# Hybrid layer: two attentions with gated, expert-mixed feed-forward blocks

A Trainium2 kernel in raw Bass, and a series of changes to it. Each change is traced through the code, then its result is given.

The layer runs two attentions and a feed-forward routine `ffn`, which handles B = 4 batches of 1024 rows and can first project an attention's output into `t["x"]`. In `ffn` the vector engine normalizes rows, forms the gate `g` and mixes eight experts' weights into `mw1`, `mw2` and `mb1`; the tensor engine mixes their output biases in `psG`, and the vector engine copies them to `mb2`. The scalar engine copies transposed data out of `psT` and applies Sqrt, Relu and the gelu activation. The tensor engine does all transposes and matmuls, sharing `psT` and `psG` among several steps and alternating the two `psU` buffers. In `ffn` each engine has its own unrolled loop over batches, and named semaphores that only grow, with thresholds computed from the batch index, order the engines and the sync engine's DMAs.

## The inputs

The reference program's inputs, by name, type and shape:

~~~text
L0_attn_a_x: float32 [4, 1024, 128]
L0_attn_a_w_qkv: float32 [128, 384]
L0_attn_a_w_proj: float32 [128, 128]
L0_attn_a_b_proj: float32 [128]
L0_attn_b_norm_g: float32 [128]
L0_attn_b_norm_b: float32 [128]
L0_attn_b_Wq: float32 [128, 1024]
L0_attn_b_Wkv: float32 [128, 2048]
L0_attn_b_q_scale: float32 [64]
L0_attn_b_k_scale: float32 [64]
L0_attn_b_null_kv: float32 [16, 4, 64]
L0_attn_b_Wout: float32 [1024, 128]
L0_ffn_gate_w1: float32 [128, 128]
L0_ffn_gate_b1: float32 [128]
L0_ffn_gate_w2: float32 [8, 128]
L0_ffn_gate_b2: float32 [8]
L0_ffn_W1: float32 [512, 128]
L0_ffn_b1: float32 [512]
L0_ffn_W2: float32 [128, 512]
L0_ffn_b2: float32 [128]
L0_ffn_TW1: float32 [8, 512, 128]
L0_ffn_Tb1: float32 [8, 512]
L0_ffn_TW2: float32 [8, 128, 512]
L0_ffn_Tb2: float32 [8, 128]
~~~

## The kernel

This version passes the check below. Parts that the changes do not touch are left out, as marked.

~~~python
from contextlib import ExitStack
import concourse.bass as bass
from concourse import mybir
F32 = mybir.dt.float32
F16 = mybir.dt.float16
BF16 = mybir.dt.bfloat16
ALU = mybir.AluOpType
ACT = mybir.ActivationFunctionType
AX = mybir.AxisListType
ds = bass.ds
P = 128
B, L, D = 4, 1024, 128
NT = L // P
HA, DA = 16, 8
HB, DB = 16, 64
NNULL = 2
FF, NE = 512, 8
FB = FF // P
EPS = 1e-5
A_QK = 6 * DA
A_M = A_QK
A_POS = A_M + 3
A_KPOS = A_POS + 3 * NT
A_ROWS = A_KPOS + 3 * NT
A_SPLIT_Q = [0, 0, 0, 1, 1, 2]
A_SPLIT_K = [0, 1, 2, 0, 1, 0]
def project_a(nc, t, d):
    with ExitStack() as c:
        def sb(n, s, dt): return c.enter_context(nc.sbuf_tensor(n, s, dt))
        def ps(n, s, dt): return c.enter_context(nc.psum_tensor(n, s, dt))
        def sem(n): return c.enter_context(nc.semaphore(n))
# ... lines 32 to 54 left out
        def _(sp):
            sp.dma_start(x[:], d["x_sorted"].rearrange("b (t p) e -> p b t e", p=P)).then_inc(loaded, 16)
            sp.dma_start(wqkv[:], d["w_qkv"]).then_inc(weights, 16)
            sp.dma_start(t["identf"][:], d["identf"]).then_inc(weights, 16)
            with sp.Fori(0, B) as b:
                for i in range(2):
                    sp.wait_ge(parts_ready, 2 * b + i + 1)
                    sp.dma_start(d["parts"][ds(b * 2 + i, 1), :, :, :].rearrange("o s p q -> p (o s) q"),
                                 parts[:, i, :, :]).then_inc(stored, 16)
                sp.wait_ge(stored, 32 * b + 32)
                sp.sem_inc(pad, 1)
            sp.wait_ge(weights, 32)
        @block.vector
        def _(dve):
            v = nc.vector
            v.memset(t["v_a"][:, :, :, DA:DA + 1], 1.0)
            dve.wait_ge(loaded, 16)
            n_step = 3 + 2 * 4
            with dve.Fori(0, B) as b:
                for i in range(NT):
                    s = v.bn_stats(stats[:, i, :], x[:, ds(b, 1), i, :].rearrange("p o e -> p (o e)"))
                s.then_inc(step, 1)
                dve.wait_ge(step, n_step * b + 1)
                dve.sem_inc(pad, 1)
                for i in range(NT):
                    s = v.bn_aggr(mv[:, i, :], stats[:, i, :])
                s.then_inc(step, 1)
                dve.wait_ge(step, n_step * b + 2)
                v.tensor_scalar(var[:], mv[:, :, 1], EPS, None, ALU.add).then_inc(var_ready, 1)
                dve.wait_ge(std_ready, b + 1)
                v.reciprocal(rstd[:], std[:]).then_inc(step, 1)
                dve.wait_ge(step, n_step * b + 3)
                for i in range(NT):
                    s = v.tensor_scalar(xn[:, i, :], x[:, ds(b, 1), i, :].rearrange("p o e -> p (o e)"),
                                        mv[:, i, 0:1], rstd[:, i:i + 1], ALU.subtract, ALU.mult)
                s.then_inc(xn_ready, 1)
                for i in range(2):
                    at = n_step * b + 3 + 4 * i
                    dve.wait_ge(full_ready, 2 * b + i + 1)
                    v.tensor_copy(parts[:, i, 0, :], full[:, i, :]).then_inc(step, 1)
                    dve.wait_ge(step, at + 1)
                    v.tensor_tensor(rest[:, i, :], full[:, i, :], parts[:, i, 0, :], ALU.subtract).then_inc(step, 1)
                    dve.wait_ge(step, at + 2)
                    v.tensor_copy(parts[:, i, 1, :], rest[:, i, :]).then_inc(step, 1)
                    dve.wait_ge(step, at + 3)
                    v.tensor_tensor(parts[:, i, 2, :], rest[:, i, :], parts[:, i, 1, :],
                                    ALU.subtract).then_inc(step, 1)
                    dve.wait_ge(step, at + 4)
                    v.tensor_copy(rest[:, i, 0:1], full[:, i, 0:1]).then_inc(parts_ready, 1)
                dve.wait_ge(stored, 32 * b + 32)
                dve.sem_inc(pad, 1)
        @block.scalar
        def _(act):
            a = nc.scalar
            with act.Fori(0, B) as b:
                act.wait_ge(var_ready, b + 1)
                a.activation(std[:], var[:], ACT.Sqrt).then_inc(std_ready, 1)
                act.wait_ge(psT_ready, b + 1)
                a.activation(xnT[:], psT[:], ACT.Copy).then_inc(xnT_ready, 1)
                act.wait_ge(qk_ready, 2 * b + 1)
                a.activation(full[:, 0, :], psQK[0][:], ACT.Copy, scale=float(DA) ** -0.5).then_inc(full_ready, 1)
                act.wait_ge(qk_ready, 2 * b + 2)
                a.activation(full[:, 1, :], psQK[1][:], ACT.Copy).then_inc(full_ready, 1)
                act.wait_ge(v_ready, b + 1)
                a.activation(t["v_a"][:, :, ds(b * HA, HA), 0:DA],
                             psV[:].rearrange("p (t h e) -> p t h e", t=NT, e=DA), ACT.Copy).then_inc(v_copied, 1)
        @block.tensor
        def _(pe):
            m = nc.tensor
            pe.wait_ge(weights, 32)
            with pe.Fori(0, B) as b:
                pe.wait_ge(xn_ready, b + 1)
# ... lines 127 to 142 left out
    def __init__(self, sem, base):
        self.sem, self.base, self.n = sem, base, 0
# ... lines 145 to 148 left out
FFN_LOADS = {"gate": ("gw1", "gb1", "gw2", "gb2row", "gb2col", "tb2", "b2", "ones"),
             "up": ("w1", "tb1", "b1", "tw1"), "down": ("w2", "tw2")}
def ffn_tiles(nc, c, name, project):
    def sb(n, s, dt): return c.enter_context(nc.sbuf_tensor(f"{name}_{n}", s, dt))
# ... lines 153 to 180 left out
def ffn(nc, t, d, to, name, project):
    with ExitStack() as c:
        def sb(n, s, dt): return c.enter_context(nc.sbuf_tensor(f"{name}_{n}", s, dt))
        def ps(n, s, dt): return c.enter_context(nc.psum_tensor(f"{name}_{n}", s, dt))
# ... lines 185 to 201 left out
        mb2 = [sb(f"mb2{i}", [P, D], F32) for i in range(2)]
        u = sb("u", [P, 2, FB, 512], F32)
        psT = ps("psT", [P, L], F32)
        psG = ps("psG", [P, L], F32)
        psU = [ps(f"psU{i}", [P, 512], F32) for i in range(2)]
        psD = [ps(f"psD{i}", [P, 512], F32) for i in range(2)]
        s = {n: c.enter_context(nc.semaphore(f"{name}_{n}")) for n in (
            "opart oT_turned oT_copied projected x_in var_ready std_ready xn_ready xn_turned xnT_copied gated relu "
            "hwide g_summed gcol_summed g_ready gcol_ready mb2_summed mw1_ready mb1_ready mw2_ready mb2_ready "
            "up gelu down x_done step stored proj_loaded x_loaded gate_loaded up_loaded down_loaded").split()}
        def loaded(engine, what):
            count = {"proj": 2, "x": 1 + B}.get(what) or len(FFN_LOADS[what])
            if project or what not in ("proj", "x"):
                engine.wait_ge(s[what + "_loaded"], 16 * count)
        with nc.Block() as block:
            @block.vector
            def _(dve):
                v = nc.vector
                st = Steps(s["step"], 0)
                def run(ins):
                    dve.wait_ge(s["step"], st.after(ins))
                def x_of(b):
                    return t["x"][:, b, :, :]
                def split_out(b):
                    o = t["o_a"][:, :, b * HA:(b + 1) * HA, :].rearrange("p t h e -> p t (h e)")
                    if b:
                        dve.wait_ge(s["oT_turned"], b)
                    run(v.tensor_copy(opart[:, 0, :, :], o))
                    run(v.tensor_tensor(orest[:], o, opart[:, 0, :, :], ALU.subtract))
                    run(v.tensor_copy(opart[:, 1, :, :], orest[:]))
                    v.tensor_tensor(opart[:, 2, :, :], orest[:], opart[:, 1, :, :], ALU.subtract).then_inc(s["opart"], 1)
                    loaded(dve, "x")
                    run(v.tensor_tensor(x_of(b), x_of(b), t["bproj"][:].unsqueeze(1).broadcast_to([P, NT, D]), ALU.add))
                def normalize(b):
                    if project:
                        dve.wait_ge(s["projected"], b + 1)
                        v.tensor_tensor(x_of(b), x_of(b), psG[:].rearrange("p (t e) -> p t e", e=D), ALU.add)\
                         .then_inc(s["x_in"], 1)
                        dve.wait_ge(s["x_in"], b + 1)
                    for i in range(NT):
                        ins = v.bn_stats(stats[:, i, :], t["x"][:, b, i, :])
# ... lines 243 to 255 left out
                    dve.wait_ge(s["xn_ready"], b + 1)
                def gate(b):
                    dve.wait_ge(s["relu"], 2 * b + 2)
                    run(v.tensor_tensor(hmean[:], hsum[:, 0:1], hsum[:, 1:2], ALU.add))
                    v.tensor_scalar(hwide[:], hmean[:].broadcast_to([P, P]), 1.0 / L, None, ALU.mult)\
                     .then_inc(s["hwide"], 1)
                    dve.wait_ge(s["g_summed"], b + 1)
                    v.tensor_tensor(g[:], psG[:, 0:NE], t["gb2row"][:], ALU.add).then_inc(s["g_ready"], 1)
                    dve.wait_ge(s["g_ready"], b + 1)
                def mix(dst, src, base, ready):
                    for e in range(NE):
                        ins = v.scalar_tensor_tensor(out=dst[:], in0=src[:, e, :], scalar=g[:, e:e + 1],
                                                     in1=(base if e == 0 else dst)[:], op0=ALU.mult, op1=ALU.add)
                        if e < NE - 1:
                            run(ins)
                    ins.then_inc(ready, 1)
                def weights_up(b):
                    if b >= 2:
                        dve.wait_ge(s["down"], 2 * b - 2)
                    mix(mw1[b % 2], t["tw1"], t["w1"], s["mw1_ready"])
                    dve.wait_ge(s["mb2_summed"], b + 1)
                    v.tensor_copy(mb2[b % 2][:], psG[:, 0:D]).then_inc(s["mb2_ready"], 1)
                    run(v.tensor_tensor(gb[:], t["tb1"][:], g[:].unsqueeze(1).broadcast_to([P, FB, NE]), ALU.mult))
                    run(v.tensor_reduce(mb1[b % 2][:], gb[:], AX.X, ALU.add))
                    v.tensor_tensor(mb1[b % 2][:], mb1[b % 2][:], t["b1"][:], ALU.add).then_inc(s["mb1_ready"], 1)
                def weights_down(b):
                    mix(mw2[b % 2], t["tw2"], t["w2"], s["mw2_ready"])
                    dve.wait_ge(s["mb2_ready"], b + 1)
                    run(v.tensor_tensor(x_of(b), x_of(b), mb2[b % 2][:].unsqueeze(1).broadcast_to([P, NT, D]), ALU.add))
                def add_down(b, j):
                    xh = t["x"][:, b, j * 4:j * 4 + 4, :]
                    dve.wait_ge(s["down"], 2 * b + j + 1)
                    v.tensor_tensor(xh, xh, psD[j][:].rearrange("p (t e) -> p t e", e=D), ALU.add).then_inc(s["x_done"], 1)
                def ready(b):
                    gate(b)
                    if project and b + 1 < B:
                        split_out(b + 1)
                    if b == 0:
                        loaded(dve, "up")
                    weights_up(b)
                    if b == 0:
                        loaded(dve, "down")
                    if project:
                        weights_down(b)
                    if b + 1 < B:
                        normalize(b + 1)
                    if not project:
                        weights_down(b)
                if project:
                    split_out(0)
                normalize(0)
                loaded(dve, "gate")
                ready(0)
                for b in range(B):
                    if b + 1 < B:
                        ready(b + 1)
                    add_down(b, 0)
                    add_down(b, 1)
            @block.scalar
            def _(act):
                a = nc.scalar
                def copy_out(b):
                    act.wait_ge(s["oT_turned"], b + 1)
                    if b:
                        act.wait_ge(s["projected"], b)
                    a.activation(oT[:], psT[:], ACT.Copy).then_inc(s["oT_copied"], 1)
                def root(b):
                    act.wait_ge(s["var_ready"], b + 1)
                    a.activation(std[:], var[:], ACT.Sqrt).then_inc(s["std_ready"], 1)
                def copy_xn(b):
                    act.wait_ge(s["xn_turned"], b + 1)
                    if b >= 2:
                        act.wait_ge(s["up"], 8 * b - 8)
                    a.activation(xnT[b % 2][:], psT[:], ACT.Copy).then_inc(s["xnT_copied"], 1)
                def gate(b):
                    for j in range(2):
                        act.wait_ge(s["gated"], 2 * b + j + 1)
                        if b or j:
                            act.wait_ge(s["relu"], 2 * b + j)
                        if b and j == 0:
                            act.wait_ge(s["hwide"], b)
                        a.activation(hrelu[:], psG[:, j * 512:j * 512 + 512], ACT.Relu, bias=t["gb1"][:, 0:1],
                                     accum_out=hsum[:, j:j + 1]).then_inc(s["relu"], 1)
                def gates(b):
                    act.wait_ge(s["gcol_summed"], b + 1)
                    a.activation(gcol[:], psG[0:NE, 512:512 + P], ACT.Identity, bias=t["gb2col"][:, 0:1])\
                     .then_inc(s["gcol_ready"], 1)
                def gelu(b, j):
                    if j == 0:
                        act.wait_ge(s["mb1_ready"], b + 1)
                    if b:
                        act.wait_ge(s["down"], 2 * b - 1 + j)
                    for f in range(FB):
                        act.wait_ge(s["up"], 8 * b + 4 * j + f + 1)
                        a.activation(u[:, j, f, :], psU[f % 2][:], ACT.Gelu_apprx_tanh, bias=mb1[b % 2][:, f:f + 1])\
                         .then_inc(s["gelu"], 1)
                def prepare(b):
                    if b < B:
                        if project:
                            copy_out(b)
                        root(b)
                prepare(0)
                copy_xn(0)
                loaded(act, "gate")
                gate(0)
                gates(0)
                prepare(1)
                for b in range(B):
                    gelu(b, 0)
                    if b + 1 < B:
                        copy_xn(b + 1)
                        gate(b + 1)
                    gelu(b, 1)
                    if b + 1 < B:
                        gates(b + 1)
                    prepare(b + 2)
            @block.tensor
            def _(pe):
                m = nc.tensor
                def turn_out(b):
                    pe.wait_ge(s["opart"], b + 1)
                    if b:
                        pe.wait_ge(s["xnT_copied"], b)
                    for j in range(2):
                        for i in range(NT):
                            for k in range(3):
                                ins = m.matmul(psT[:, j * 512:j * 512 + 512], opart[:, k, i, :],
                                               t["perm"][:, i, j * 512:j * 512 + 512],
                                               start=(i == k == 0), stop=(i == NT - 1 and k == 2))
                    ins.then_inc(s["oT_turned"], 1)
                def project_out(b):
                    pe.wait_ge(s["oT_copied"], b + 1)
                    if b:
                        pe.wait_ge(s["mb2_ready"], b)
                    for i in range(NT):
                        ins = m.matmul(psG[:, i * P:(i + 1) * P], oT[:, i * P:(i + 1) * P], t["wproj"][:],
                                       start=True, stop=True)
                    ins.then_inc(s["projected"], 1)
                def turn_xn(b):
                    pe.wait_ge(s["xn_ready"], b + 1)
                    if project:
                        pe.wait_ge(s["oT_copied"], b + 1)
                    elif b:
                        pe.wait_ge(s["xnT_copied"], b)
                    for i in range(NT):
                        ins = m.transpose(psT[:, i * P:(i + 1) * P], xn[:, i, :], t["identf"][:])
                    ins.then_inc(s["xn_turned"], 1)
                def gate(b):
                    pe.wait_ge(s["xnT_copied"], b + 1)
                    if project:
                        pe.wait_ge(s["x_in"], b + 1)
                    if b:
                        pe.wait_ge(s["mb2_ready"], b)
                        pe.wait_ge(s["gcol_ready"], b)
                    for j in range(2):
                        m.matmul(psG[:, j * 512:j * 512 + 512], t["gw1"][:], xnT[b % 2][:, j * 512:j * 512 + 512],
                                 start=True, stop=True).then_inc(s["gated"], 1)
                def gates(b):
                    pe.wait_ge(s["relu"], 2 * b + 2)
                    pe.wait_ge(s["hwide"], b + 1)
                    m.matmul(psG[:, 0:NE], hwide[:], t["gw2"][:], start=True, stop=True).then_inc(s["g_summed"], 1)
                    m.matmul(psG[0:NE, 512:512 + P], t["gw2"][:], hwide[:], start=True, stop=True)\
                     .then_inc(s["gcol_summed"], 1)
                    pe.wait_ge(s["gcol_ready"], b + 1)
                    pe.wait_ge(s["g_ready"], b + 1)
                    m.matmul(psG[:, 0:D], gcol[:], t["tb2"][:], start=True, stop=False)
                    m.matmul(psG[:, 0:D], t["ones"][0:1, :], t["b2"][:], start=False, stop=True)\
                     .then_inc(s["mb2_summed"], 1)
                def up(b, j):
                    if j == 0:
                        pe.wait_ge(s["mw1_ready"], b + 1)
                    for f in range(FB):
                        n = 8 * b + 4 * j + f
                        if n >= 2:
                            pe.wait_ge(s["gelu"], n - 1)
                        m.matmul(psU[f % 2][:], mw1[b % 2][:, f * P:(f + 1) * P], xnT[b % 2][:, j * 512:j * 512 + 512],
                                 start=True, stop=True).then_inc(s["up"], 1)
                def down(b, j):
                    pe.wait_ge(s["gelu"], 8 * b + 4 * j + 4)
                    if j == 0:
                        pe.wait_ge(s["mw2_ready"], b + 1)
                    if b:
                        pe.wait_ge(s["x_done"], 2 * b - 1 + j)
                    for i in range(4):
                        for f in range(FB):
                            ins = m.matmul(psD[j][:, i * P:(i + 1) * P], u[:, j, f, i * P:(i + 1) * P],
                                           mw2[b % 2][:, f * P:(f + 1) * P], start=(f == 0), stop=(f == FB - 1))
                    ins.then_inc(s["down"], 1)
                def prepare(b):
                    if project and b < B:
                        turn_out(b)
                        project_out(b)
                loaded(pe, "proj")
                prepare(0)
                turn_xn(0)
                loaded(pe, "gate")
                gate(0)
                gates(0)
                prepare(1)
                for b in range(B):
                    up(b, 0)
                    if b + 1 < B:
                        turn_xn(b + 1)
                        gate(b + 1)
                    up(b, 1)
                    if b + 1 < B:
                        gates(b + 1)
                    if project and b + 2 < B:
                        turn_out(b + 2)
                    down(b, 0)
                    if project and b + 2 < B:
                        project_out(b + 2)
                    down(b, 1)
            @block.sync
            def _(sp):
                if project:
                    for n in ("perm", "wproj"):
                        sp.dma_start(t[n][:], d[n]).then_inc(s["proj_loaded"], 16)
                    sp.dma_start(t["bproj"][:], d["bproj"].broadcast_to([P, D])).then_inc(s["x_loaded"], 16)
                    for b in range(B):
                        sp.dma_start(t["x"][:, b], d["x"][b].rearrange("(t p) e -> p t e", p=P)).then_inc(s["x_loaded"], 16)
                for what, names in FFN_LOADS.items():
                    for n in names:
                        of = d[n].broadcast_to([P, NE]) if n == "gb2row" else d[n]
                        sp.dma_start(t[n][:], of).then_inc(s[what + "_loaded"], 16)
                for b in range(B):
                    sp.wait_ge(s["x_done"], 2 * b + 2)
                    sp.dma_start(to[b].rearrange("(t p) e -> p t e", p=P), t["x"][:, b, :, :]).then_inc(s["stored"], 16)
                sp.wait_ge(s["stored"], 16 * B)
def attend_a(nc, t, d, g):
    NPAIR = HA
    NLOAD = 12 * 16
    NCONST = 4
    AHEAD = 6
    LAST = NT - 1 - AHEAD // 2
    TURN = LAST + 2
    VW = 32
# ... lines 493 to 510 left out
    def use_of_turn(p):
        return (2 * NT, 0) if p == 0 else use(p - 1, TURN, "turn")
    with ExitStack() as c:
        def sb(n, s, dt): return c.enter_context(nc.sbuf_tensor(n, s, dt))
        def ps(n, s, dt): return c.enter_context(nc.psum_tensor(n, s, dt))
        def sem(n): return c.enter_context(nc.semaphore(n))
# ... lines 517 to 535 left out
        def _(sp):
            def load(b):
                for i in range(6):
                    for side, to, of in ((0, q, A_SPLIT_Q[i]), (1, k, A_SPLIT_K[i])):
                        src = d["parts"][ds(g * 4 + b * 2 + side, 1), of, :, :].rearrange("o (h e) q -> e (o h) q", e=DA)
                        sp.dma_start(to[i * DA:(i + 1) * DA, b * HA:(b + 1) * HA, :], src).then_inc(loaded, 16)
            load(0)
            sp.dma_start(k[A_M:A_ROWS], d["a_krows"].unsqueeze(1).broadcast_to([A_ROWS - A_M, 2 * HA, L]))\
# ... lines 544 to 547 left out
            sp.dma_start(t["identb"][:], d["identb"]).then_inc(consts, 16)
            sp.wait_ge(loaded, NLOAD)
            load(1)
            for p in range(NPAIR):
# ... lines 552 to 555 left out
                sp.wait_ge(m_loaded, 48 * p + 48)
            sp.wait_ge(loaded, 2 * NLOAD)
        @block.gpsimd
        def _(pool):
# ... lines 560 to 603 left out
        def _(dve):
            v = nc.vector
            def maximum(p, tile, r, which):
# ... lines 607 to 609 left out
                v.tensor_reduce(mx[:, tile:tile + 1], psM[which][:], AX.X, ALU.max,
                                negate=True).then_inc(use_done, 1)
            def split(p, r):
                dve.wait_ge(use_done, r + 1)
                v.tensor_copy(mparts[:, 0, :], mx[:]).then_inc(m_split, 1)
                dve.wait_ge(m_split, 4 * p + 1)
                v.tensor_tensor(mrest[:], mx[:], mparts[:, 0, :], ALU.subtract).then_inc(m_split, 1)
                dve.wait_ge(m_split, 4 * p + 2)
                v.tensor_copy(mparts[:, 1, :], mrest[:]).then_inc(m_split, 1)
                dve.wait_ge(m_split, 4 * p + 3)
                v.tensor_tensor(mparts[:, 2, :], mrest[:], mparts[:, 1, :], ALU.subtract).then_inc(m_split, 1)
            def take_turned(p):
# ... lines 622 to 625 left out
                v.tensor_copy(mT[:], psM[which][0:3 * 2 * NT, 0:P // 2].bitcast(BF16)).then_inc(use_done, 1)
            def normalize(i, r, which):
                o = psM[which][:, 0:4 * P].rearrange("p (c g e) -> p c g e", c=NT // 2, e=VW)
                dve.wait_ge(use_ready, r + 1)
                v.reciprocal(rsum[:], o[:, :, :, DA]).then_inc(inverted, 1)
                dve.wait_ge(inverted, 2 * i + 1)
                for h in range(2):
                    to = t["o_a"][:, :, ds(g * 2 * HA + i * 2 + h, 1), :].rearrange("p (f c) o e -> p f c (o e)", f=2)
                    s = v.tensor_tensor(to, o[:, :, 2 * h:2 * h + 2, 0:DA].rearrange("p c f e -> p f c e"),
                                        rsum[:, :, 2 * h:2 * h + 2].rearrange("p c f -> p f c").unsqueeze(3)
                                        .broadcast_to([P, 2, NT // 2, DA]), ALU.mult)
                    s.then_inc(use_done if h else inverted, 1)
                dve.wait_ge(use_done, r + 1)
            def pair(i, odd):
# ... lines 640 to 663 left out
        def _(pe):
# ... lines 665 to 680 left out
            def max_scores(p, tile, r, which):
                if tile == 0:
                    pe.wait_ge(loaded, NLOAD * (p // (HA // 2) + 1))
                if r >= 2:
                    pe.wait_ge(use_done, r - 1)
# ... lines 686 to 691 left out
            def turn_max(p):
# ... lines 693 to 695 left out
                mm.transpose(psM[which][:, 0:P // 2].bitcast(BF16),
                             mparts[:].rearrange("p s t -> p (s t)"), t["identb"][:]).then_inc(use_ready, 1)
            def turn_out(i, r, which):
                pe.wait_ge(oT_ready, i + 1)
                pe.wait_ge(use_done, r - 1)
                for qc in range(NT // 2):
                    s = mm.transpose(psM[which][:, qc * P:(qc + 1) * P], oT[:, qc * P:(qc + 1) * P], t["identf"][:])
                s.then_inc(use_ready, 1)
# ... lines 704 to 750 left out
A_SEMS = ("consts loaded s_ready exp_done near_done pv_done use_ready use_done m_split m_loaded v_zeroed "
          "m_zeroed v_staged oT_ready inverted").split()
def attention_a(nc, t, d):
    with ExitStack() as c:
        t["sems_a"] = {n: c.enter_context(nc.semaphore("aa_" + n)) for n in A_SEMS}
# ... lines 756 to 758 left out
HALF = HB // 2
B_BIAS = 3
B_BLOCK = 3 * NT
B_M = DB + B_BIAS + B_BLOCK
B_ROWS = B_M + 3
UNITS = NT * (NT + 1) // 2 * P // 512
BLOCKS = [(q, kb) for q in range(NT) for kb in range(q + 1)]
MAX_TILES = [[(7, 0)], [(6, 0)], [(5, 0)], [(4, 0)], [(3, 0), (2, 512)], [(1, 0), (0, 256)]]
USES = len(MAX_TILES) + 1
NULL_COL = 512
T_P1, T_P1B, T_P2, T_M = 0, 32, 64, 96
RING = 6
LAG = 3
LO_POOL = (0, 1, 5, 7)
B_SEMS = ("rows proj q_sq k_sq summed rooted rn q_normed k_normed q_scaled q_hi k_hi v_hi "
# ... lines 774 to 776 left out
def tiles_b(nc, c):
    def sb(n, s, dt): return c.enter_context(nc.sbuf_tensor("tb_" + n, s, dt))
    return {
# ... lines 780 to 792 left out
        "norm_sems": {n: c.enter_context(nc.semaphore("bn_" + n)) for n in ("dve", "var", "std", "pe", "pad")},
        "sems": {n: c.enter_context(nc.semaphore("b_" + n)) for n in B_SEMS},
    }
def load_b(nc, t, d):
    s = t["norm_sems"]
    with ExitStack() as c:
        def sb(n, s, dt): return c.enter_context(nc.sbuf_tensor("lb_" + n, s, dt))
# ... lines 800 to 808 left out
        psN = c.enter_context(nc.psum_tensor("lb_psN", [P, 512], F32))
        landed, step, rooted, summed = (c.enter_context(nc.semaphore("lb_" + n)) for n in ("landed", "step", "root", "sum"))
# ... lines 811 to 813 left out
        def _(sp):
            for n in names:
                sp.dma_start(t[n][:], d[n]).then_inc(landed, 16)
            sp.dma_start(t["x"][:], d["mid"].rearrange("b (t p) e -> p b t e", p=P)).then_inc(landed, 16)
            sp.dma_start(t["c"][:], d["q_scale"].broadcast_to([P, DB])).then_inc(landed, 16)
            sp.dma_start(ks[:], d["k_scale"].broadcast_to([P, DB])).then_inc(landed, 16)
            for i in range(2):
                sp.dma_start(nk[i * DB:(i + 1) * DB], d["null_k"]).then_inc(landed, 16)
            sp.dma_start(diag[:], d["b_diag"]).then_inc(landed, 16)
            sp.dma_start(t["null_b"][DB:B_M], d["b_nrows"]).then_inc(landed, 16)
            sp.dma_start(nv[:, :, 0:DB], d["null_v"]).then_inc(landed, 16)
            for n in range(HALF):
                sp.dma_start(t["qb"][DB:B_M, n, :], d["b_qrows"]).then_inc(landed, 16)
            sp.wait_ge(landed, 16 * n_dma)
        @block.tensor
        def _(pe):
            pe.wait_ge(step, 5)
            nc.tensor.matmul(psN[:, 0:HB * NNULL], halves[:], sq[:].rearrange("p h n -> p (h n)"),
                             start=True, stop=True).then_inc(summed, 1)
        @block.scalar
        def _(act):
            act.wait_ge(summed, 1)
            nc.scalar.activation(root[:], psN[:, 0:HB * NNULL].rearrange("p (h n) -> p h n", n=NNULL), ACT.Sqrt)\
              .then_inc(rooted, 1)
        @block.vector
        def _(dve):
            v = nc.vector
            st = Steps(step, 0)
            def run(ins):
                dve.wait_ge(step, st.after(ins))
            run(v.memset(halves[:], 0.5))
            run(v.memset(t["v1"][:, :, :, DB:DB + 1], 1.0))
# ... lines 846 to 860 left out
def norm_b(nc, t, b):
    s = t["norm_sems"]
    with ExitStack() as c:
        def sb(n, s, dt): return c.enter_context(nc.sbuf_tensor("nb_" + n, s, dt))
# ... lines 865 to 867 left out
        psT = [c.enter_context(nc.psum_tensor(f"nb_psT{i}", [P, L], F32)) for i in range(2)]
# ... lines 869 to 871 left out
            def _(dve):
                st = Steps(s["dve"], b * n_dve)
                ins = layer_norm(nc.vector, dve, st, s["dve"],
                                 lambda i: t["x"][:, ds(b, 1), i, :].rearrange("p o e -> p (o e)"),
                                 xl, w, s["std"], b * 2 + 1, s["var"])
                dve.wait_ge(s["dve"], st.after(ins))
                ins = layer_norm(nc.vector, dve, st, s["dve"], lambda i: xl[:, i, :], xq, w, s["std"], b * 2 + 2, s["var"])
                dve.wait_ge(s["dve"], st.after(ins))
                dve.sem_inc(w["pad"], 1)
                assert st.n == n_dve
            @block.scalar
            def _(act):
                for i in range(2):
                    act.wait_ge(s["var"], b * 2 + i + 1)
                    nc.scalar.activation(w["std"][:], w["var"][:], ACT.Sqrt).then_inc(s["std"], 1)
                act.wait_ge(s["pe"], b * 2 + 1)
                nc.scalar.activation(t["xlT"][:], psT[0][:], ACT.Copy)
                act.wait_ge(s["pe"], b * 2 + 2)
                nc.scalar.activation(t["xqT"][:], psT[1][:], ACT.Identity, bias=t["norm_b"][:, 0:1],
                                     scale=t["norm_g"][:, 0:1])
            @block.tensor
            def _(pe):
                for j, x in enumerate((xl, xq)):
                    pe.wait_ge(s["dve"], b * n_dve + 4 * j + 4)
                    for i in range(NT):
                        ins = nc.tensor.transpose(psT[j][:, i * P:(i + 1) * P], x[:, i, :], t["identf"][:])
                    ins.then_inc(s["pe"], 1)
def project_b(nc, t, d, hf):
    s = t["sems"]
    W = HALF * DB
    with ExitStack() as c:
        def sb(n, s, dt): return c.enter_context(nc.sbuf_tensor("pb_" + n, s, dt))
# ... lines 904 to 912 left out
        ps = [[c.enter_context(nc.psum_tensor(f"pb_ps{n}{i}", [P, HALF, DB], F32)) for i in range(2)] for n in "qkv"]
        psX = [c.enter_context(nc.psum_tensor(f"pb_psX{i}", [P, HALF, P], F16)) for i in range(2)]
        with nc.Block() as block:
            @block.sync
            def _(sp):
                rows = d["b_krows"][ds(hf, 1), :, :, :].rearrange("o r h k -> r (o h) k")
                sp.dma_start(t["kb"][DB:B_ROWS, :, :], rows).then_inc(s["rows"], 16)
                sp.dma_start(t["kc"][DB:B_M, :, :], rows[0:B_M - DB]).then_inc(s["rows"], 16)
                for n in ("null_a", "null_b", "null_v"):
                    sp.dma_start(t[n + "h"][:], t[n][:, ds(hf * HALF, HALF)]).then_inc(s["rows"], 16)
                for i in range(4):
                    cols = slice(i * 2 * P, (i + 1) * 2 * P)
                    sp.wait_ge(s["qa_done"], 2 * i + 2)
                    sp.dma_start(t["qb"][0:DB, :, cols], t["qa"][0:DB, :, cols]).then_inc(s["rows"], 16)
                    sp.wait_ge(s["ka_done"], 2 * i + 2)
                    sp.dma_start(t["kc"][0:DB, :, cols], t["ka"][0:DB, :, cols]).then_inc(s["rows"], 16)
                sp.wait_ge(s["rows"], 16 * 13)
            @block.tensor
            def _(pe):
                m = nc.tensor
                for i in range(NT + 2):
                    if i < NT:
                        for j, (x, w, done) in enumerate((("xqT", "wq", "q_normed"), ("xlT", "wk", "k_normed"),
# ... lines 936 to 938 left out
                            m.matmul(ps[j][i % 2][:].rearrange("p h e -> p (h e)"), t[x][:, i * P:(i + 1) * P],
                                     t[w][:, ds(hf * W, W)], start=True, stop=True).then_inc(s["proj"], 1)
                    if i >= 2:
                        k = i - 2
# ... lines 943 to 956 left out
            def _(act):
                a = nc.scalar
                for i in range(NT + 2):
                    if i < NT:
                        for j, name in enumerate(("q_sq", "k_sq")):
                            act.wait_ge(s["proj"], i * 3 + j + 1)
                            if i >= 2:
                                act.wait_ge(s["summed"], (i - 2) * 2 + j + 1)
                            a.activation(sq[:, i % 2, j], ps[j][i % 2][:], ACT.Square).then_inc(s[name], 1)
                        act.wait_ge(s["proj"], i * 3 + 3)
                        a.activation(t["v1"][:, i, :, 0:DB], ps[2][i % 2][:], ACT.Copy).then_inc(s["v_hi"], 1)
                    if 1 <= i <= NT:
# ... lines 969 to 977 left out
                    if i < NT:
                        act.wait_ge(s["summed"], i * 2 + 2)
                        a.activation(root[:, i % 2], ss[:, i % 2], ACT.Sqrt).then_inc(s["rooted"], 1)
                    if i >= 2:
                        k = i - 2
# ... lines 983 to 987 left out
            def _(pool):
                g = nc.gpsimd
                for i in range(NT + 1):
                    if i >= 1:
                        k = i - 1
                        pool.wait_ge(s["q_hi"], k + 1)
                        g.tensor_tensor(qp[:, k % 2, :, 1, :], qc[:, k % 2], qp[:, k % 2, :, 0, :], ALU.subtract)\
                         .then_inc(s["q_lo"], 1)
                    if i < NT:
                        pool.wait_ge(s["q_normed"], i + 1)
                        if i >= 2:
                            pool.wait_ge(s["q_lo"], i - 1)
                        g.tensor_tensor(qc[:, i % 2], qn[:, i % 2], t["c"][:].unsqueeze(1).broadcast_to([P, HALF, DB]),
                                        ALU.mult).then_inc(s["q_scaled"], 1)
            @block.vector
            def _(dve):
                v = nc.vector
                for i in range(NT + 2):
# ... lines 1006 to 1018 left out
                    if i < NT:
                        dve.wait_ge(s["rooted"], i + 1)
                        v.tensor_scalar(root[:, i % 2], root[:, i % 2], 1e-12, None, ALU.max).then_inc(s["rn"], 1)
                        dve.wait_ge(s["rn"], i * 2 + 1)
                        v.reciprocal(rn[:, i % 2], root[:, i % 2]).then_inc(s["rn"], 1)
                        dve.wait_ge(s["rn"], i * 2 + 2)
                        for j, (to, name) in enumerate(((qn, "q_normed"), (kn, "k_normed"))):
# ... lines 1026 to 1037 left out
def attend_b(nc, t):
    s = t["sems"]
    with ExitStack() as c:
        def sb(n, s, dt): return c.enter_context(nc.sbuf_tensor("ab_" + n, s, dt))
        def ps(n, s, dt): return c.enter_context(nc.psum_tensor("ab_" + n, s, dt))
# ... lines 1043 to 1058 left out
        LO_DVE = [u for u in range(UNITS) if u not in LO_POOL]
# ... lines 1060 to 1063 left out
        SPLIT = 2
        EARLY = {6: [0], 7: [1], 8: [2]}
        LATE = {0: [3, 4], 1: [5], 5: [6]}
# ... lines 1067 to 1070 left out
        with nc.Block() as block:
            @block.tensor
            def _(pe):
# ... lines 1074 to 1076 left out
                def scores(n, par, u):
# ... lines 1078 to 1081 left out
                    S = psS[(par + u) % 2]
# ... lines 1083 to 1091 left out
                def max_tile(n, par, k):
                    M = psM[(par + k) % 2]
# ... lines 1094 to 1114 left out
                def values(n, par, u):
# ... lines 1116 to 1124 left out
                    if u in LO_POOL:
                        pe.wait_ge(s["lo_pool"], n * len(LO_POOL) + LO_POOL.index(u) + 1)
                    else:
                        pe.wait_ge(s["lo_dve"], n * len(LO_DVE) + LO_DVE.index(u) + 1)
                    r = (3 * par + u) % RING
                    for i, (q, kb) in enumerate(BLOCKS[4 * u:4 * u + 4]):
# ... lines 1131 to 1158 left out
            def _(sp):
                def store_max(n):
                    sp.wait_ge(s["use_done"], use(n, USES - 1) + 1)
                    for i in range(3):
                        to = t["qb"][B_M + i:B_M + i + 1, ds(n, 1), :].rearrange("r o (q e) -> r (o q) e", e=P)
                        sp.dma_start(to, turned[T_M + i * NT:T_M + (i + 1) * NT, :]).then_inc(s["m_loaded"], 16)
                    sp.wait_ge(s["m_loaded"], n * 48 + 48)
                for n in range(HALF):
                    store_max(n)
# ... lines 1168 to 1188 left out
            def _(pool):
                p = nc.gpsimd
                p.memset(turn[:], 0.0).then_inc(s["pool_chain"], 1)
                def maximum(n):
                    base = n * 6 + 1
                    step = [0]
                    def run(ins):
                        ins.then_inc(s["pool_chain"], 1)
                        step[0] += 1
                        pool.wait_ge(s["pool_chain"], base + step[0])
                    pool.wait_ge(s["nm_ready"], n + 1)
                    pool.wait_ge(s["pool_chain"], base)
# ... lines 1201 to 1226 left out
            def _(dve):
                v = nc.vector
                def max_tile(n, par, k):
                    M = psM[(par + k) % 2]
# ... lines 1231 to 1276 left out
def out_b(nc, t, hf, b):
    s = t["sems"]
    C = HALF * DB // P
    with ExitStack() as c:
        oT = c.enter_context(nc.sbuf_tensor("ob_oT", [P, 2, C * P], F32))
        psT = [c.enter_context(nc.psum_tensor(f"ob_psT{i}", [P, C * P], F32)) for i in range(2)]
        psX = [c.enter_context(nc.psum_tensor(f"ob_psX{i}", [P, P], F32)) for i in range(2)]
# ... lines 1284 to 1305 left out
            def _(act):
                for i in range(NT):
                    act.wait_ge(s["turned_out"], i + 1)
                    if i >= 2:
                        act.wait_ge(s["out_ready"], i - 1)
                    nc.scalar.activation(oT[:, i % 2, :], psT[i % 2][:], ACT.Copy).then_inc(s["out_copied"], 1)
            @block.vector
            def _(dve):
                for i in range(NT):
                    dve.wait_ge(s["out_ready"], i + 1)
                    x = t["x"][:, ds(b, 1), i, :].rearrange("p o e -> p (o e)")
                    nc.vector.tensor_tensor(x, x, psX[i % 2][:], ALU.add).then_inc(s["out_added"], 1)
# ... lines 1318 to 1322 left out
        def _(sp):
            sp.sem_clear(range(numbers[0], numbers[-1] + 1))
def attention_b(nc, t, d):
    with nc.Fori(0, B) as b:
        norm_b(nc, t, b)
        with nc.Fori(0, 2) as hf:
            project_b(nc, t, d, hf)
            with nc.sbuf_tensor("o_b", [P, NT, HALF * DB], F32) as o_b:
# ... lines 1331 to 1334 left out
def hybrid_layer(nc, d):
    def sb(c, n, s, dt): return c.enter_context(nc.sbuf_tensor(n, s, dt))
    d["parts"] = nc.dram_tensor("parts", (2 * B, 3, P, L), BF16, kind="Internal").ap()
    d["mid"] = nc.dram_tensor("mid", (B, L, D), F32, kind="Internal").ap()
# ... lines 1339 to 1454 left out
def kernel(**inputs):
# ... lines 1456 to 1469 left out
    d = {n: nc.dram_tensor(f"in_{n}_dram", v.shape, mybir.dt.from_np(v.dtype), kind="ExternalInput").ap()
         for n, v in arrays.items()}
    d["out"] = nc.dram_tensor("out_0_dram", (B, L, D), F32, kind="ExternalOutput").ap()
# ... lines 1473 to 1476 left out
~~~

## The check

Each version is built for the chip and then run in the instruction-level simulator with its race detector on. The run must end, and the outputs must be finite and agree with the reference within bounds. A version can fail by a data race (a PSUM bank conflict among them), a semaphore race, a deadlock, NaN or inf, wrong values, a read of memory that it has not written, or a refusal by the build. The simulator fills memory that was never written with NaN and refuses most reads of bytes that still belong to an earlier tile.

## Change 1, to the kernel above

~~~diff
--- before.py
+++ after.py
@@ -208,11 +208,11 @@
         s = {n: c.enter_context(nc.semaphore(f"{name}_{n}")) for n in (
             "opart oT_turned oT_copied projected x_in var_ready std_ready xn_ready xn_turned xnT_copied gated relu "
             "hwide g_summed gcol_summed g_ready gcol_ready mb2_summed mw1_ready mb1_ready mw2_ready mb2_ready "
-            "up gelu down x_done step stored proj_loaded x_loaded gate_loaded up_loaded down_loaded").split()}
+            "up gelu down x_done step stored proj_loaded gate_loaded up_loaded down_loaded").split()}
         def loaded(engine, what):
-            count = {"proj": 2, "x": 1 + B}.get(what) or len(FFN_LOADS[what])
-            if project or what not in ("proj", "x"):
-                engine.wait_ge(s[what + "_loaded"], 16 * count)
+            names = ("wproj", "bproj", "perm", "x", "x", "x", "x") if what == "proj" else FFN_LOADS[what]
+            if what != "proj" or project:
+                engine.wait_ge(s[what + "_loaded"], 16 * len(names))
         with nc.Block() as block:
             @block.vector
             def _(dve):
@@ -230,7 +230,7 @@
                     run(v.tensor_tensor(orest[:], o, opart[:, 0, :, :], ALU.subtract))
                     run(v.tensor_copy(opart[:, 1, :, :], orest[:]))
                     v.tensor_tensor(opart[:, 2, :, :], orest[:], opart[:, 1, :, :], ALU.subtract).then_inc(s["opart"], 1)
-                    loaded(dve, "x")
+                    loaded(dve, "proj")
                     run(v.tensor_tensor(x_of(b), x_of(b), t["bproj"][:].unsqueeze(1).broadcast_to([P, NT, D]), ALU.add))
                 def normalize(b):
                     if project:
@@ -269,7 +269,7 @@
                         if e < NE - 1:
                             run(ins)
                     ins.then_inc(ready, 1)
-                def weights_up(b):
+                def weights(b):
                     if b >= 2:
                         dve.wait_ge(s["down"], 2 * b - 2)
                     mix(mw1[b % 2], t["tw1"], t["w1"], s["mw1_ready"])
@@ -278,7 +278,6 @@
                     run(v.tensor_tensor(gb[:], t["tb1"][:], g[:].unsqueeze(1).broadcast_to([P, FB, NE]), ALU.mult))
                     run(v.tensor_reduce(mb1[b % 2][:], gb[:], AX.X, ALU.add))
                     v.tensor_tensor(mb1[b % 2][:], mb1[b % 2][:], t["b1"][:], ALU.add).then_inc(s["mb1_ready"], 1)
-                def weights_down(b):
                     mix(mw2[b % 2], t["tw2"], t["w2"], s["mw2_ready"])
                     dve.wait_ge(s["mb2_ready"], b + 1)
                     run(v.tensor_tensor(x_of(b), x_of(b), mb2[b % 2][:].unsqueeze(1).broadcast_to([P, NT, D]), ALU.add))
@@ -286,29 +285,23 @@
                     xh = t["x"][:, b, j * 4:j * 4 + 4, :]
                     dve.wait_ge(s["down"], 2 * b + j + 1)
                     v.tensor_tensor(xh, xh, psD[j][:].rearrange("p (t e) -> p t e", e=D), ALU.add).then_inc(s["x_done"], 1)
-                def ready(b):
-                    gate(b)
-                    if project and b + 1 < B:
-                        split_out(b + 1)
-                    if b == 0:
-                        loaded(dve, "up")
-                    weights_up(b)
-                    if b == 0:
-                        loaded(dve, "down")
-                    if project:
-                        weights_down(b)
-                    if b + 1 < B:
-                        normalize(b + 1)
-                    if not project:
-                        weights_down(b)
-                if project:
-                    split_out(0)
-                normalize(0)
+                def prepare(b):
+                    if b < B:
+                        if project:
+                            split_out(b)
+                        normalize(b)
+                prepare(0)
                 loaded(dve, "gate")
-                ready(0)
+                gate(0)
+                loaded(dve, "up")
+                loaded(dve, "down")
+                weights(0)
+                prepare(1)
                 for b in range(B):
                     if b + 1 < B:
-                        ready(b + 1)
+                        gate(b + 1)
+                        weights(b + 1)
+                        prepare(b + 2)
                     add_down(b, 0)
                     add_down(b, 1)
             @block.scalar
@@ -361,13 +354,11 @@
                 gates(0)
                 prepare(1)
                 for b in range(B):
-                    gelu(b, 0)
                     if b + 1 < B:
                         copy_xn(b + 1)
                         gate(b + 1)
+                    gelu(b, 0)
                     gelu(b, 1)
-                    if b + 1 < B:
-                        gates(b + 1)
                     prepare(b + 2)
             @block.tensor
             def _(pe):
@@ -453,27 +444,28 @@
                 gates(0)
                 prepare(1)
                 for b in range(B):
-                    up(b, 0)
                     if b + 1 < B:
                         turn_xn(b + 1)
                         gate(b + 1)
-                    up(b, 1)
+                    up(b, 0)
                     if b + 1 < B:
                         gates(b + 1)
+                    up(b, 1)
+                    down(b, 0)
                     if project and b + 2 < B:
                         turn_out(b + 2)
-                    down(b, 0)
+                    down(b, 1)
                     if project and b + 2 < B:
                         project_out(b + 2)
-                    down(b, 1)
             @block.sync
             def _(sp):
                 if project:
-                    for n in ("perm", "wproj"):
-                        sp.dma_start(t[n][:], d[n]).then_inc(s["proj_loaded"], 16)
-                    sp.dma_start(t["bproj"][:], d["bproj"].broadcast_to([P, D])).then_inc(s["x_loaded"], 16)
                     for b in range(B):
-                        sp.dma_start(t["x"][:, b], d["x"][b].rearrange("(t p) e -> p t e", p=P)).then_inc(s["x_loaded"], 16)
+                        sp.dma_start(t["x"][:, b], d["x"][b].rearrange("(t p) e -> p t e", p=P)).then_inc(s["proj_loaded"], 16)
+                        if b == 0:
+                            for n in ("bproj", "perm", "wproj"):
+                                of = d[n].broadcast_to([P, D]) if n == "bproj" else d[n]
+                                sp.dma_start(t[n][:], of).then_inc(s["proj_loaded"], 16)
                 for what, names in FFN_LOADS.items():
                     for n in names:
                         of = d[n].broadcast_to([P, NE]) if n == "gb2row" else d[n]
~~~

The change counts the x and projection loads on proj_loaded alone, merges weights_up and weights_down, and reorders the main loops of ffn's three compute engines, with gates(b + 1) no longer called in the scalar loop. Two things are to be checked: whether gcol_ready reaches every count that the tensor engine waits for, and whether proj_loaded at 112 covers every DMA its waiters depend on.

`gcol_ready` is incremented in one place, the Identity activation in the scalar engine's `def gates(b):`. That function is now called once, as `gates(0)` before the loop, so the semaphore stops at 1. The tensor engine still calls `gates(b + 1)` after `up(b, 0)`. In `gates(1)` it issues the `g_summed` and `gcol_summed` matmuls and then meets `pe.wait_ge(s["gcol_ready"], b + 1)`, which asks for 2. No scalar instruction supplies it.

The other engines stop in turn. `up(0, 1)` stands behind `gates(1)`, so `up` stays at 4, and the scalar engine in `gelu(0, 1)` waits for 8 * 0 + 4 * 1 + 0 + 1 = 5. The vector engine passes `gate(1)`, since `g_summed` reaches 2, and in `weights(1)` waits for `mb2_summed` >= 2, whose matmul stands behind the tensor engine's blocked wait.

For the loads, `names` has seven entries, so the threshold is 112. The sync block issues four `x` DMAs plus `bproj`, `perm` and `wproj`, and 7 * 16 = 112 is reached only when all have landed. That place holds; the kernel deadlocks in `gates(1)`.

Verdict: it deadlocks.

Result: the version deadlocked.

~~~text
DeadlockException: Deadlock detected!
simulate(): machine quiescent with 21 timeline(s) still parked — deadlock:
  core 0 I-6542: parked on SemWait { wait: SyncWait { sync_type: semaphore, id: 147, ant_name: Some("f1_mb2_summed"), wait_mode: sem_ge_imm, wait_value: Some(2), wait_reg: None }, receive_overhead_ns: 7 }
  core 0 I-6543: parked on DeviceAcquire { device: Engine { engine: DVE, component: WAIT_STAGE }, role: OTHER, parts: DeviceParts { mask: 65535, mode: 0 } }
  core 0 I-6545: parked on DeviceAcquire { device: Engine { engine: DVE, component: WAIT_STAGE }, role: OTHER, parts: DeviceParts { mask: 65535, mode: 0 } }
  core 0 I-6547: parked on DeviceAcquire { device: Engine { engine: DVE, component: WAIT_STAGE }, role: OTHER, parts: DeviceParts { mask: 65535, mode: 0 } }
[cut]
~~~

## Change 2, to the kernel above

~~~diff
--- before.py
+++ after.py
@@ -208,11 +208,11 @@
         s = {n: c.enter_context(nc.semaphore(f"{name}_{n}")) for n in (
             "opart oT_turned oT_copied projected x_in var_ready std_ready xn_ready xn_turned xnT_copied gated relu "
             "hwide g_summed gcol_summed g_ready gcol_ready mb2_summed mw1_ready mb1_ready mw2_ready mb2_ready "
-            "up gelu down x_done step stored proj_loaded x_loaded gate_loaded up_loaded down_loaded").split()}
+            "up gelu down x_done step stored proj_loaded gate_loaded up_loaded down_loaded").split()}
         def loaded(engine, what):
-            count = {"proj": 2, "x": 1 + B}.get(what) or len(FFN_LOADS[what])
-            if project or what not in ("proj", "x"):
-                engine.wait_ge(s[what + "_loaded"], 16 * count)
+            names = ("wproj", "bproj", "perm", "x", "x", "x", "x") if what == "proj" else FFN_LOADS[what]
+            if what != "proj" or project:
+                engine.wait_ge(s[what + "_loaded"], 16 * len(names))
         with nc.Block() as block:
             @block.vector
             def _(dve):
@@ -230,7 +230,7 @@
                     run(v.tensor_tensor(orest[:], o, opart[:, 0, :, :], ALU.subtract))
                     run(v.tensor_copy(opart[:, 1, :, :], orest[:]))
                     v.tensor_tensor(opart[:, 2, :, :], orest[:], opart[:, 1, :, :], ALU.subtract).then_inc(s["opart"], 1)
-                    loaded(dve, "x")
+                    loaded(dve, "proj")
                     run(v.tensor_tensor(x_of(b), x_of(b), t["bproj"][:].unsqueeze(1).broadcast_to([P, NT, D]), ALU.add))
                 def normalize(b):
                     if project:
@@ -269,7 +269,7 @@
                         if e < NE - 1:
                             run(ins)
                     ins.then_inc(ready, 1)
-                def weights_up(b):
+                def weights(b):
                     if b >= 2:
                         dve.wait_ge(s["down"], 2 * b - 2)
                     mix(mw1[b % 2], t["tw1"], t["w1"], s["mw1_ready"])
@@ -278,7 +278,6 @@
                     run(v.tensor_tensor(gb[:], t["tb1"][:], g[:].unsqueeze(1).broadcast_to([P, FB, NE]), ALU.mult))
                     run(v.tensor_reduce(mb1[b % 2][:], gb[:], AX.X, ALU.add))
                     v.tensor_tensor(mb1[b % 2][:], mb1[b % 2][:], t["b1"][:], ALU.add).then_inc(s["mb1_ready"], 1)
-                def weights_down(b):
                     mix(mw2[b % 2], t["tw2"], t["w2"], s["mw2_ready"])
                     dve.wait_ge(s["mb2_ready"], b + 1)
                     run(v.tensor_tensor(x_of(b), x_of(b), mb2[b % 2][:].unsqueeze(1).broadcast_to([P, NT, D]), ALU.add))
@@ -286,29 +285,23 @@
                     xh = t["x"][:, b, j * 4:j * 4 + 4, :]
                     dve.wait_ge(s["down"], 2 * b + j + 1)
                     v.tensor_tensor(xh, xh, psD[j][:].rearrange("p (t e) -> p t e", e=D), ALU.add).then_inc(s["x_done"], 1)
-                def ready(b):
-                    gate(b)
-                    if project and b + 1 < B:
-                        split_out(b + 1)
-                    if b == 0:
-                        loaded(dve, "up")
-                    weights_up(b)
-                    if b == 0:
-                        loaded(dve, "down")
-                    if project:
-                        weights_down(b)
-                    if b + 1 < B:
-                        normalize(b + 1)
-                    if not project:
-                        weights_down(b)
-                if project:
-                    split_out(0)
-                normalize(0)
+                def prepare(b):
+                    if b < B:
+                        if project:
+                            split_out(b)
+                        normalize(b)
+                prepare(0)
                 loaded(dve, "gate")
-                ready(0)
+                gate(0)
+                loaded(dve, "up")
+                loaded(dve, "down")
+                weights(0)
+                prepare(1)
                 for b in range(B):
                     if b + 1 < B:
-                        ready(b + 1)
+                        gate(b + 1)
+                        weights(b + 1)
+                        prepare(b + 2)
                     add_down(b, 0)
                     add_down(b, 1)
             @block.scalar
@@ -361,13 +354,13 @@
                 gates(0)
                 prepare(1)
                 for b in range(B):
-                    gelu(b, 0)
                     if b + 1 < B:
                         copy_xn(b + 1)
                         gate(b + 1)
-                    gelu(b, 1)
+                    gelu(b, 0)
                     if b + 1 < B:
                         gates(b + 1)
+                    gelu(b, 1)
                     prepare(b + 2)
             @block.tensor
             def _(pe):
@@ -453,27 +446,28 @@
                 gates(0)
                 prepare(1)
                 for b in range(B):
-                    up(b, 0)
                     if b + 1 < B:
                         turn_xn(b + 1)
                         gate(b + 1)
-                    up(b, 1)
+                    up(b, 0)
                     if b + 1 < B:
                         gates(b + 1)
+                    up(b, 1)
+                    down(b, 0)
                     if project and b + 2 < B:
                         turn_out(b + 2)
-                    down(b, 0)
+                    down(b, 1)
                     if project and b + 2 < B:
                         project_out(b + 2)
-                    down(b, 1)
             @block.sync
             def _(sp):
                 if project:
-                    for n in ("perm", "wproj"):
-                        sp.dma_start(t[n][:], d[n]).then_inc(s["proj_loaded"], 16)
-                    sp.dma_start(t["bproj"][:], d["bproj"].broadcast_to([P, D])).then_inc(s["x_loaded"], 16)
                     for b in range(B):
-                        sp.dma_start(t["x"][:, b], d["x"][b].rearrange("(t p) e -> p t e", p=P)).then_inc(s["x_loaded"], 16)
+                        sp.dma_start(t["x"][:, b], d["x"][b].rearrange("(t p) e -> p t e", p=P)).then_inc(s["proj_loaded"], 16)
+                        if b == 0:
+                            for n in ("bproj", "perm", "wproj"):
+                                of = d[n].broadcast_to([P, D]) if n == "bproj" else d[n]
+                                sp.dma_start(t[n][:], of).then_inc(s["proj_loaded"], 16)
                 for what, names in FFN_LOADS.items():
                     for n in names:
                         of = d[n].broadcast_to([P, NE]) if n == "gb2row" else d[n]
~~~

The change counts the x and projection loads on proj_loaded alone, merges weights_up and weights_down into weights, and reorders the vector, scalar and tensor engines' main loops in ffn. Two things are to be checked: whether the three new orders leave no cycle among the waits on gelu, gcol_ready, x_done and projected, and whether each write of psG and psT follows the last read of its earlier contents.

On the scalar and tensor engines `gate(b + 1)` now precedes the first half of batch b. In `up(b, 0)`, n = 8b + 2 is the first to need a `gelu` of batch b; that activation needs `up` 8b + 1, already issued, `mb1_ready` from `weights(b)` and `down` 2b - 1. Scalar `gates(b + 1)` follows `gelu(b, 0)`, so `gcol_ready` reaches b + 2 before `up(b, 1)` and `gelu(b, 1)` meet. `down(b, j)` needs `x_done` 2b - 1 + j from `add_down(b - 1, j)`, which stands behind `normalize(b + 1)`. That needs `projected` b + 2, and `project_out(b + 1)` closes the tensor engine's iteration b - 1, after `weights(b)` and scalar `copy_out(b + 1)`. Each of these waits looks backwards.

For `psG`, `project_out(b)` waits for `mb2_ready` b. `gate(b)` waits for `x_in` b + 1, `mb2_ready` b and `gcol_ready` b. `gates(b)` waits for `relu` 2b + 2, and before rewriting `psG[:, 0:D]` for `gcol_ready` and `g_ready` b + 1.

For `psT`, `turn_out(b)` waits for `xnT_copied` b, and `turn_xn(b)` for `oT_copied` b + 1, or `xnT_copied` b without projection. Each overwrite follows its last reader.

Verdict: it passes the check.

Result: the version passed the check.

## Change 3, on top of change 2

This one passes the check and is taken as given; later changes start from it.

~~~diff
--- before.py
+++ after.py
@@ -223,6 +223,8 @@
                 def x_of(b):
                     return t["x"][:, b, :, :]
                 def split_out(b):
+                    if b >= B:
+                        return
                     o = t["o_a"][:, :, b * HA:(b + 1) * HA, :].rearrange("p t h e -> p t (h e)")
                     if b:
                         dve.wait_ge(s["oT_turned"], b)
~~~

## Change 4, on top of change 3

~~~diff
--- before.py
+++ after.py
@@ -275,35 +275,35 @@
                     if b >= 2:
                         dve.wait_ge(s["down"], 2 * b - 2)
                     mix(mw1[b % 2], t["tw1"], t["w1"], s["mw1_ready"])
-                    dve.wait_ge(s["mb2_summed"], b + 1)
-                    v.tensor_copy(mb2[b % 2][:], psG[:, 0:D]).then_inc(s["mb2_ready"], 1)
                     run(v.tensor_tensor(gb[:], t["tb1"][:], g[:].unsqueeze(1).broadcast_to([P, FB, NE]), ALU.mult))
                     run(v.tensor_reduce(mb1[b % 2][:], gb[:], AX.X, ALU.add))
                     v.tensor_tensor(mb1[b % 2][:], mb1[b % 2][:], t["b1"][:], ALU.add).then_inc(s["mb1_ready"], 1)
                     mix(mw2[b % 2], t["tw2"], t["w2"], s["mw2_ready"])
+                    dve.wait_ge(s["mb2_summed"], b + 1)
+                    v.tensor_copy(mb2[b % 2][:], psG[:, 0:D]).then_inc(s["mb2_ready"], 1)
                     dve.wait_ge(s["mb2_ready"], b + 1)
                     run(v.tensor_tensor(x_of(b), x_of(b), mb2[b % 2][:].unsqueeze(1).broadcast_to([P, NT, D]), ALU.add))
                 def add_down(b, j):
                     xh = t["x"][:, b, j * 4:j * 4 + 4, :]
                     dve.wait_ge(s["down"], 2 * b + j + 1)
                     v.tensor_tensor(xh, xh, psD[j][:].rearrange("p (t e) -> p t e", e=D), ALU.add).then_inc(s["x_done"], 1)
-                def prepare(b):
-                    if b < B:
-                        if project:
-                            split_out(b)
-                        normalize(b)
-                prepare(0)
+                if project:
+                    split_out(0)
+                normalize(0)
                 loaded(dve, "gate")
                 gate(0)
                 loaded(dve, "up")
                 loaded(dve, "down")
+                if project:
+                    split_out(1)
                 weights(0)
-                prepare(1)
                 for b in range(B):
                     if b + 1 < B:
+                        normalize(b + 1)
                         gate(b + 1)
+                        if project:
+                            split_out(b + 2)
                         weights(b + 1)
-                        prepare(b + 2)
                     add_down(b, 0)
                     add_down(b, 1)
             @block.scalar
@@ -331,7 +331,6 @@
                             act.wait_ge(s["hwide"], b)
                         a.activation(hrelu[:], psG[:, j * 512:j * 512 + 512], ACT.Relu, bias=t["gb1"][:, 0:1],
                                      accum_out=hsum[:, j:j + 1]).then_inc(s["relu"], 1)
-                def gates(b):
                     act.wait_ge(s["gcol_summed"], b + 1)
                     a.activation(gcol[:], psG[0:NE, 512:512 + P], ACT.Identity, bias=t["gb2col"][:, 0:1])\
                      .then_inc(s["gcol_ready"], 1)
@@ -344,26 +343,26 @@
                         act.wait_ge(s["up"], 8 * b + 4 * j + f + 1)
                         a.activation(u[:, j, f, :], psU[f % 2][:], ACT.Gelu_apprx_tanh, bias=mb1[b % 2][:, f:f + 1])\
                          .then_inc(s["gelu"], 1)
-                def prepare(b):
-                    if b < B:
-                        if project:
-                            copy_out(b)
-                        root(b)
-                prepare(0)
+                if project:
+                    copy_out(0)
+                root(0)
                 copy_xn(0)
                 loaded(act, "gate")
                 gate(0)
-                gates(0)
-                prepare(1)
                 for b in range(B):
-                    if b + 1 < B:
+                    more = b + 1 < B
+                    if more and project:
+                        copy_out(b + 1)
+                    if more and not project:
+                        root(b + 1)
+                    gelu(b, 0)
+                    if more and project:
+                        root(b + 1)
+                    if more:
                         copy_xn(b + 1)
+                    gelu(b, 1)
+                    if more:
                         gate(b + 1)
-                    gelu(b, 0)
-                    if b + 1 < B:
-                        gates(b + 1)
-                    gelu(b, 1)
-                    prepare(b + 2)
             @block.tensor
             def _(pe):
                 m = nc.tensor
@@ -436,31 +435,29 @@
                             ins = m.matmul(psD[j][:, i * P:(i + 1) * P], u[:, j, f, i * P:(i + 1) * P],
                                            mw2[b % 2][:, f * P:(f + 1) * P], start=(f == 0), stop=(f == FB - 1))
                     ins.then_inc(s["down"], 1)
-                def prepare(b):
-                    if project and b < B:
-                        turn_out(b)
-                        project_out(b)
-                loaded(pe, "proj")
-                prepare(0)
+                if project:
+                    loaded(pe, "proj")
+                    turn_out(0)
+                    project_out(0)
                 turn_xn(0)
                 loaded(pe, "gate")
                 gate(0)
                 gates(0)
-                prepare(1)
                 for b in range(B):
-                    if b + 1 < B:
+                    more = b + 1 < B
+                    if more and project:
+                        turn_out(b + 1)
+                        project_out(b + 1)
+                    up(b, 0)
+                    if more:
                         turn_xn(b + 1)
+                    up(b, 1)
+                    if more:
                         gate(b + 1)
-                    up(b, 0)
-                    if b + 1 < B:
+                    down(b, 0)
+                    if more:
                         gates(b + 1)
-                    up(b, 1)
-                    down(b, 0)
-                    if project and b + 2 < B:
-                        turn_out(b + 2)
                     down(b, 1)
-                    if project and b + 2 < B:
-                        project_out(b + 2)
             @block.sync
             def _(sp):
                 if project:
~~~

The change moves the mb2 copy behind the mw2 mix, folds the scalar engine's gates into gate, and interleaves the next batch's projection, normalization and gating with up, gelu and down in a new order. Two things are to be checked: whether the three engines' waits form no cycle around gcol_summed, mb2_ready and gelu, and whether psG keeps each result until its last reader has finished.

Scalar `gate(b + 1)` issues both Relu activations, bringing `relu` to 2b + 4, before its wait for `gcol_summed` b + 2. The vector engine then gives `hwide` b + 2, and tensor `gates(b + 1)` needs only those two for its first matmuls, so `gcol_ready` and `g_ready` follow. `down(b, 0)`, ahead of it, needs `gelu` 8b + 4, `mw2_ready` b + 1 and `x_done` 2b - 1, all earlier. `gelu(b, 1)` precedes scalar `gate(b + 1)`, so the 8b + 8 for `down(b, 1)` needs no gate of the next batch; `copy_xn(b + 1)` before it needs `turn_xn(b + 1)`, which stands before `up(b, 1)`. `mb2_ready` b + 1 comes from `weights(b)` once `gates(b)` has summed, and `gates(b)` precedes `project_out(b + 1)`.

`psG[:, 0:D]` now waits longer for its copy, but the next writers, `project_out(b + 1)` and `gate(b + 1)`, both wait for `mb2_ready` b + 1. `gate(b + 1)` also waits for `x_in` b + 2, the projection's reader, and `gcol_ready` b + 1. `gates(b + 1)` waits for both Relu reads, and for `g_ready` and `gcol_ready` b + 2 before writing the `tb2` product over the gate sums.

Verdict: it passes the check.

Result: the version passed the check.
